# A change to a kernel

A Trainium2 kernel in raw Bass. Each change is traced through the code before it is run; then its result is given, and at the end why.

## The inputs

From the reference program:

~~~python
kernel_name = 'mk_xattn_ffn_d2_seqx_r8_ad4d0c'
~~~

The reference program's inputs, by name, type and shape:

~~~text
x: float32 [2, 512, 128]
ctx_1024: float32 [2, 77, 128]
mask_BxS2_bk0: bool [2, 77]
L0_xattn_Wq: float32 [128, 128]
L0_xattn_Wk: float32 [128, 128]
L0_xattn_Wv: float32 [128, 128]
L0_xattn_Wo: float32 [128, 128]
L0_ffn_W1: float32 [8, 512, 128]
L0_ffn_W2: float32 [8, 128, 512]
L0_ffn_Wr: float32 [8, 128]
L1_xattn_rms_scale: float32 [128]
L1_xattn_q_w: float32 [4, 128, 32]
L1_xattn_kv_w: float32 [2, 1, 128, 32]
L1_xattn_out_w: float32 [4, 32, 128]
L1_ffn_W: float32 [128, 128]
L1_ffn_Wp: float32 [32, 128]
L1_ffn_bp: float32 [32]
L1_ffn_sim: float32 [32, 4]
L1_ffn_temp: float32 [1]
L1_ffn_Wd0: float32 [1, 128]
L1_ffn_Wu0: float32 [128, 1]
L1_ffn_Wd1: float32 [2, 128]
L1_ffn_Wu1: float32 [128, 2]
L1_ffn_Wd2: float32 [4, 128]
L1_ffn_Wu2: float32 [128, 4]
L1_ffn_Wd3: float32 [8, 128]
L1_ffn_Wu3: float32 [128, 8]
~~~

## The kernel

This version passes the check below. Parts that the changes do not touch are left out, as marked.

~~~python
import concourse.bass as bass
from concourse import mybir
from contextlib import ExitStack
P = 128
B, S, D = 2, 512, 128
NT = S // P
TILES = B * NT
NQ, TQ = 4, 2
SQ = TQ * P
KC = 77
KCP = 80
H0, HD0 = 16, 8
GH = 4
G0 = H0 // GH
VS = GH * HD0
NB, BK = 3, 103
KB = (0, 103, 205)
H1, HD1 = 4, 32
E, F = 8, 512
FC = F // P
E1 = 4
RANKS = [1, 2, 4, 8]
RMAX = max(RANKS)
RSUM = E1 * RMAX
PROJ = 32
LAG = 4
NH = 6
NST = 4
NY = 3
PAIRS = FC // 2
UQ = E * PAIRS
UNITS = NQ * UQ
NEVER = -(2.0 ** 100)
CLAMP = 4.605170185988091
EULER = 2.718281828459045
def columns(*widths):
    out, at = {}, 0
    for name, n in widths:
        out[name] = slice(at, at + n)
        at += n
    return out, at
# ... lines 42 to 45 left out
W1, W1W = columns(("r", E), ("q", D), ("qrot", D), ("k", D), ("krot", D), ("v", HD1), ("o", D), ("rms", 1),
                  ("pd", PROJ + E1 + RSUM), ("base", D), ("up", D), ("bp", PROJ + E1), ("sim", E1 * PROJ), ("temp", 1))
def fused_layers(nc, x, ctx_nat, ctx_t, ctx_4, mask, c0, w0, c1, w1, up_w, down_w, out):
# ... lines 49 to 51 left out
    ALU = mybir.AluOpType
    ACT = mybir.ActivationFunctionType
    AX = mybir.AxisListType
    UH = NB * 2
    with ExitStack() as ctx:
        def sb(name, shape, dt=fp32):
            return ctx.enter_context(nc.sbuf_tensor(name, shape, dt))
        def sem(name):
            return ctx.enter_context(nc.semaphore(name))
        def sems(name, n=B):
            return [sem(f"{name}{k}") for k in range(n)]
        PS = ctx.enter_context(nc.psum_tensor("PS", [P, 8, 512], fp32))
# ... lines 64 to 67 left out
        X = sb("X", [P, TILES, D])
        Z = sb("Z", [P, TILES, D])
        stats = sb("stats", [P, TILES, 6]); mv = sb("mv", [P, TILES, 2])
        rstd = sb("rstd", [P, TILES]); ve = sb("ve", [P, TILES]); mhalf = sb("mhalf", [P, TILES]); one = sb("one", [P, 1])
        ZT = sb("ZT", [P, B * S])
# ... lines 73 to 98 left out
        OnT1, rs1, gdT = flat[:, 4 * SQ:5 * SQ], flat[:, 5 * SQ:6 * SQ], flat[0:RSUM, 6 * SQ:7 * SQ]
# ... lines 100 to 103 left out
        simn = sb("simn", [P, E1, PROJ]); sims = sb("sims", [P, E1]); tscale = sb("tscale", [P, 1])
        ld_x = sems("ld_x"); ld_id = sem("ld_id"); ld_ctx = sem("ld_ctx"); ld_ctx4 = sem("ld_ctx4"); ld_wk = sem("ld_wk"); ld_wq = sem("ld_wq"); ld_wvo = sem("ld_wvo")
        ld_c0 = sem("ld_c0"); ld_c1 = sem("ld_c1"); ld_w1 = sem("ld_w1"); ld_ctxn = sem("ld_ctxn")
        ld_mask = sem("ld_mask"); ld_up = sems("ld_up", NST); ld_down = sem("ld_down")
        dve_step = sem("dve_step"); pool_step = sem("pool_step")
        stats0_ok = sems("stats0_ok"); rstd0_ok = sems("rstd0_ok"); z0_ok = sems("z0_ok"); zt0_ps = sems("zt0_ps"); zt0_ok = sems("zt0_ok")
        stats_ok = sems("stats_ok", NQ); rstd_ok = sems("rstd_ok", NQ); z_ok = sems("z_ok", NQ); zt_ps = sems("zt_ps", NQ); zt_ok = sems("zt_ok", NQ); x_ok = sems("x_ok", NQ)
        warm_ok = sem("warm_ok"); consts = sem("consts"); idr_ok = sem("idr_ok"); kones = sem("kones")
        k_ps = sem("k_ps"); k_hi = sem("k_hi"); k2_ok = sem("k2_ok"); k_ok = sems("k_ok"); v_ps = sem("v_ps"); v_ok = sem("v_ok")
        q_ps = sems("q_ps"); q_hi = sems("q_hi"); q_raw = sem("q_raw"); q_ok = sems("q_ok")
        nat_ps = sem("nat_ps"); nat_max = sem("nat_max"); m_cat = sem("m_cat"); m_ps = sem("m_ps"); m_even = sem("m_even"); m_odd = sem("m_odd")
        sc_ps = sem("sc_ps"); exp_ok = sem("exp_ok"); pv_ok = sem("pv_ok")
        ont_ok = sem("ont_ok"); proj_ps = sem("proj_ps")
        w_hi = sem("w_hi"); w_up = sem("w_up"); z_hi = sems("z_hi", NQ); zsplit_ok = sems("zsplit_ok", NQ)
        lg_ps = sem("lg_ps"); lg_read = sem("lg_read"); margin = sem("margin"); gw_ok = sem("gw_ok")
        h_ps = sem("h_ps"); silu_ok = sem("silu_ok"); down_ok = sem("down_ok"); y_used = sem("y_used")
        c_ss = sem("c_ss"); c_rms = sem("c_rms"); mn_ok = sem("mn_ok"); mn_ps = sem("mn_ps"); mnt_ok = sem("mnt_ok")
        kv1_ps = sem("kv1_ps"); kv1_read = sem("kv1_read"); kb_ok = sem("kb_ok"); k1_ok = sem("k1_ok"); w1s_ok = sem("w1s_ok"); fill_ok = sem("fill_ok")
        q1_ps = sem("q1_ps"); q1_rot = sem("q1_rot"); q1_hi = sem("q1_hi"); q1_ok = sem("q1_ok")
        nat1_ps = sem("nat1_ps"); sub1_ok = sem("sub1_ok"); exp1_ok = sem("exp1_ok")
        tr1_ps = sem("tr1_ps"); pt1_ok = sem("pt1_ok"); pv1_ok = sem("pv1_ok")
        ont1_ok = sem("ont1_ok"); proj1_ps = sem("proj1_ps")
        sim_ss = sem("sim_ss"); sim_rn = sem("sim_rn"); g_ok = sem("g_ok"); wm_ps = sem("wm_ps"); wm_ok = sem("wm_ok"); base_ps = sem("base_ps"); t_min = sem("t_min"); t_exp = sem("t_exp")
        pd_ps = sem("pd_ps"); pss_ok = sem("pss_ok"); prn_ok = sem("prn_ok"); d_ok = sem("d_ok"); ex_ok = sem("ex_ok")
        gd_ok = sem("gd_ok"); gd_ps = sem("gd_ps"); gdt_ok = sem("gdt_ok"); f_ps = sem("f_ps")
        stored = sem("stored")
        x_d = x.rearrange("b (t p) d -> p (b t) d", p=P)
        out_d = out.rearrange("b (t p) d -> p (b t) d", p=P)
        QBANK = ((1, 2, 3, 4), (1, 2, 3, 1))
        TURN1 = (4, 5, 6, 7)
        OUT0 = (5, 5, 6, 7)
        TURN2 = (6, 6, 6, 0)
        QK = (7, 7, 7, 1)
        NAT1 = ((6, 7), (6, 7), (6, 7), (2, 3))
        PV1 = (6, 6, 6, 0)
        LASTPV = (0, 7)
        OUT1 = (7, 7, 7, 1)
        TURN3 = (5, 5, 5, 2)
        PD = (5, 5, 5, 3)
        GD = (5, 5, 6, 6)
        LAST = (5, 5, 5, 4)
        UP = (5, 5, 6, 7)
        ROUTES = (slice(0, 2), slice(2, 4), slice(4, 8))
        def quarter(q):
            return slice(q * TQ, (q + 1) * TQ)
        def columns_of(q):
            return slice(q * SQ, (q + 1) * SQ)
        def tiles(b):
            return slice(b * NT, (b + 1) * NT)
        def tokens(b):
            return slice(b * S, (b + 1) * S)
        block = ctx.enter_context(nc.Block())
        @block.sync
        def _(sp):
            def part(cols):
                return w0[:, cols]
            sp.dma_start(X[:, tiles(0), :], x_d[:, tiles(0), :]).then_inc(ld_x[0], 16)
            sp.dma_start(W0s[:, W0["q"]], part(W0["q"])).then_inc(ld_wq, 16)
            sp.dma_start(X[:, tiles(1), :], x_d[:, tiles(1), :]).then_inc(ld_x[1], 16)
            sp.dma_start(ctx4[:, :, :], ctx_4).then_inc(ld_ctx4, 16)
            sp.dma_start(W0s[:, W0["v"].start:W0["o"].stop], part(slice(W0["v"].start, W0["o"].stop))).then_inc(ld_wvo, 16)
            sp.dma_start(C1s[:, :], c1).then_inc(ld_c1, 16)
            sp.dma_start(W1s[:, :], w1).then_inc(ld_w1, 16)
            sp.dma_start(ctxn[:, :, :], ctx_nat).then_inc(ld_ctxn, 16)
            sp.dma_start(maskw[:, :], mask).then_inc(ld_mask, 16)
            for e in range(NST):
                sp.dma_start(Wst[:, e, :], up_w[e]).then_inc(ld_up[e], 16)
            for half in range(2):
                es = slice(half * E // 2, (half + 1) * E // 2)
                sp.dma_start(W2s[:, es, :, :], down_w[:, es, :, :]).then_inc(ld_down, 16)
            for e in range(NST, E):
                sp.wait_ge(w_up, e - NST + 1)
                sp.dma_start(Wst[:, e - NST, :], up_w[e]).then_inc(ld_up[e - NST], 16)
            for q in range(NQ):
                sp.wait_ge(x_ok[q], 3)
                sp.dma_start(out_d[:, quarter(q), :], X[:, quarter(q), :]).then_inc(stored, 16)
            sp.wait_ge(stored, 16 * NQ)
        @block.gpsimd
        def _(pool):
            def link(ins, count=[0]):
                count[0] += 1
                ins.then_inc(pool_step, 1)
                pool.wait_ge(pool_step, count[0])
            def inverse_root_first(b):
                pool.wait_ge(stats0_ok[b], 1)
                nc.gpsimd.tensor_tensor(rstd[:, tiles(b)], ve[:, tiles(b)], mhalf[:, tiles(b)], ALU.pow).then_inc(rstd0_ok[b], 1)
                pool.wait_ge(rstd0_ok[b], 1)
            def inverse_root(layer, q):
                pool.wait_ge(stats_ok[q], layer)
                nc.gpsimd.tensor_tensor(rstd[:, quarter(q)], ve[:, quarter(q)], mhalf[:, quarter(q)], ALU.pow).then_inc(rstd_ok[q], 1)
                pool.wait_ge(rstd_ok[q], layer)
            def split_weights(e):
                k = e % NST
                pool.wait_ge(ld_up[k], 16 * (e // NST + 1))
                nc.gpsimd.tensor_tensor(W1hi[:, e, :], Wst[:, k, :], one[:, :].broadcast_to([P, F]), ALU.mult).then_inc(w_hi, 1)
                pool.wait_ge(w_hi, e + 1)
                nc.gpsimd.tensor_tensor(W1lo[:, e, :], Wst[:, k, :], W1hi[:, e, :].bitcast(fp32), ALU.subtract).then_inc(w_up, 1)
                pool.wait_ge(w_up, e + 1)
            def proj_norms(q):
                pool.wait_ge(pss_ok, q + 1)
                nc.gpsimd.tensor_tensor(rn[:, quarter(q)], ss[:, quarter(q)], mhalf[:, quarter(q)], ALU.pow).then_inc(prn_ok, 1)
                pool.wait_ge(prn_ok, q + 1)
            def low_rank_power(q):
                pool.wait_ge(d_ok, q + 1)
                nc.gpsimd.tensor_tensor(ex[:, quarter(q), :], euler[:, :, :], ex[:, quarter(q), :], ALU.pow).then_inc(ex_ok, 1)
                pool.wait_ge(ex_ok, q + 1)
            link(nc.gpsimd.memset(mhalf[:, :], -0.5))
# ... lines 211 to 274 left out
        def _(act):
# ... lines 276 to 279 left out
            def copy(to, source):
                return nc.scalar.activation(to, source, ACT.Copy)
            def zt_first(b):
                act.wait_ge(zt0_ps[b], 1)
                copy(ZT[:, tokens(b)], PS[:, 0, :]).then_inc(zt0_ok[b], 1)
            def q_high(b, g):
                act.wait_ge(q_ps[b], g + 1)
                copy(Qaug[0:96, b, g, :], PS[0:96, QBANK[b][g], :]).then_inc(q_hi[b], 1)
                if b:
                    copy(H[32:64, g, :], PS[32:64, QBANK[b][g], :]).then_inc(q_raw, 1)
            def k_high(n):
                act.wait_ge(k_ps, n + 1)
                copy(K2[:, 2 * n:2 * n + 2, :, :].rearrange("p g b k -> p (g b k)"), PS[0:96, 6 + n, 0:2 * B * KC]).then_inc(k_hi, 1)
            def m_rows(b):
                act.wait_ge(m_ps, b + 1)
                for g in (0, 2):
                    copy(Qaug[96:P, b, g, :], PS[32 * g:32 * g + 32, 4, :]).then_inc(m_even, 1)
            def exps(b, u):
                n = UH * b + u
                act.wait_ge(sc_ps, n + 1)
                if b:
                    act.wait_ge(pv_ok, u // 2 + 1)
                bank = 2 * (n % 2)
                nc.scalar.activation(PT[:, u, :, :], PS[0:BK, bank:bank + 2, :], ACT.Exp,
                                     scale=float(HD0) ** -0.5).then_inc(exp_ok, 1)
            def z_split(q):
                act.wait_ge(zt_ps[q], 1)
                copy(Zhi[:, columns_of(q)], PS[:, TURN1[q], 0:SQ]).then_inc(z_hi[q], 1)
                copy(ZT[:, columns_of(q)], PS[:, TURN1[q], 0:SQ]).then_inc(zt_ok[q], 1)
            def key_ones(b):
                act.wait_ge(ld_c0, 16)
                copy(Kaug[96:P, b, :, :], C0s[96:P, C0["ones"]].unsqueeze(1).broadcast_to([32, G0, GH * KC])).then_inc(kones, 1)
# ... lines 312 to 331 left out
            def hidden(u):
                act.wait_ge(h_ps, u + 1)
                if u >= NH:
                    act.wait_ge(down_ok, u - NH + 1)
                nc.scalar.activation(H[:, u % NH, :], PS[:, u % 2, :], ACT.Silu).then_inc(silu_ok, 1)
            def half_tanh(n):
                act.wait_ge(margin, n + 1)
                nc.scalar.activation(gw[:, 0, ROUTES[n]], gw[:, 0, ROUTES[n]], ACT.Tanh, scale=0.5).then_inc(gw_ok, 1)
            def zt_copy(layer, q):
                act.wait_ge(zt_ps[q], layer)
                copy(ZT[:, columns_of(q)], PS[:, (TURN2, TURN3)[layer - 2][q], 0:SQ]).then_inc(zt_ok[q], 1)
            def q1_high(q):
                act.wait_ge(q1_rot, q + 1)
                copy(Q1hi[:, columns_of(q)], Qr[:, 0, :]).then_inc(q1_hi, 1)
            def exp1(q, t, n):
                act.wait_ge(rstd_ok[q], 2)
                for k in range(t, t + n):
                    act.wait_ge(sub1_ok, TQ * q + k + 1)
                    nc.scalar.activation(Pn1[:, k, :], Pn1[:, k, :], ACT.Exp, scale=rstd[:, q * TQ + k:q * TQ + k + 1]).then_inc(exp1_ok, 1)
            def turned_copy(q, t):
                act.wait_ge(tr1_ps, TQ * q + t + 1)
                if q:
                    act.wait_ge(pv1_ok, q)
                copy(PT1[:, :, t * P:(t + 1) * P], PS[0:KC, NAT1[q][t], :].rearrange("p (h n) -> p h n", h=H1)).then_inc(pt1_ok, 1)
            def low_rank_exp(q):
                act.wait_ge(d_ok, q + 1)
                nc.scalar.activation(ex[:, quarter(q), :], ex[:, quarter(q), :], ACT.Exp).then_inc(ex_ok, 1)
            def gated_down_copy(q):
                act.wait_ge(gd_ps, q + 1)
                copy(gdT, PS[0:RSUM, GD[q], 0:SQ]).then_inc(gdt_ok, 1)
            for u in range(UNITS):
                hidden(u)
# ... lines 364 to 381 left out
                if m >= 1:
                    if k == 5:
                        zt_copy(2, m - 1)
                    if k == 8:
                        q1_high(m - 1)
# ... lines 387 to 389 left out
                        turned_copy(m - 1, 0)
                        turned_copy(m - 1, 1)
                if m >= 2:
                    if k == 6:
                        zt_copy(3, m - 2)
                    if k == 13:
                        gated_down_copy(m - 2)
            nc.scalar.preload_act_table(ACT.Exp)
            zt_copy(2, 3)
            zt_copy(3, 2)
            exp1(3, 0, TQ)
            turned_copy(3, 0)
            turned_copy(3, 1)
            gated_down_copy(2)
            low_rank_exp(2)
            zt_copy(3, 3)
            low_rank_exp(3)
            gated_down_copy(3)
        @block.vector
        def _(dve):
            def link(ins, count=[0]):
                count[0] += 1
                ins.then_inc(dve_step, 1)
                dve.wait_ge(dve_step, count[0])
            def moments(span, layer, done):
                for t in range(span.start, span.stop):
                    last = nc.vector.bn_stats(stats[:, t, :], X[:, t, :])
                link(last)
                for t in range(span.start, span.stop):
                    last = nc.vector.bn_aggr(mv[:, t, :], stats[:, t, :])
                link(last)
                e1, e2 = 1e-5, 1e-6
                a, c = (HD1 * (1.0 + e2), HD1 * e1 * e2) if layer == 2 else (1.0, e1)
                nc.vector.tensor_scalar(ve[:, span], mv[:, span, 1], a, c, ALU.mult, ALU.add).then_inc(done, 1)
            def scaled(span, done):
                for t in range(span.start, span.stop):
                    last = nc.vector.tensor_scalar(Z[:, t, :], X[:, t, :], mv[:, t, 0:1], rstd[:, t:t + 1],
                                                   ALU.subtract, ALU.mult)
                last.then_inc(done, 1)
            def stats_first(b):
                dve.wait_ge(ld_x[b], 16)
                moments(tiles(b), 0, stats0_ok[b])
            def apply_first(b):
                dve.wait_ge(rstd0_ok[b], 1)
                scaled(tiles(b), z0_ok[b])
            def norm_stats(layer, q):
                if layer == 2:
                    dve.wait_ge(y_used, E * (q + 1))
                else:
                    dve.wait_ge(x_ok[q], 1 + layer // 3)
                moments(quarter(q), layer, stats_ok[q])
            def norm_apply(layer, q):
                dve.wait_ge(rstd_ok[q], layer)
                scaled(quarter(q), z_ok[q])
            def add_to_x(q, bank, at):
                nc.vector.tensor_tensor(X[:, quarter(q), :], PS[:, bank, at:at + SQ].rearrange("p (t d) -> p t d", d=D),
                                        X[:, quarter(q), :], ALU.add).then_inc(x_ok[q], 1)
            def k_low(n):
                dve.wait_ge(k_hi, n + 1)
                lo = K2[64:96, 2 * n:2 * n + 2, :, :].rearrange("p g b k -> p (g b k)")
                nc.vector.tensor_tensor(lo, PS[64:96, 6 + n, 0:2 * B * KC], lo.bitcast(fp32), ALU.subtract).then_inc(k2_ok, 1)
            def k_spread():
                dve.wait_ge(k2_ok, 2)
                dve.wait_ge(ld_c0, 16)
                nc.vector.tensor_tensor(Kaug[0:96, 0, :, :].rearrange("p g (i k) -> p g i k", i=GH), K2[:, :, 0, :].bitcast(fp32).unsqueeze(2).broadcast_to([96, G0, GH, KC]),
                                        C0s[0:96, C0["block"]].rearrange("p (i k) -> p i k", i=GH).unsqueeze(1).broadcast_to([96, G0, GH, KC]), ALU.mult).then_inc(k_ok[0], 1)
            def v_blocks(b):
                dve.wait_ge(v_ps, b + 1)
                nc.vector.tensor_tensor(V2[:, b, :, :, :], PS[0:BK, (0, 6)[b], 0:NB * D].rearrange("p (j g v) -> p j g v", j=NB, g=G0),
                                        C0s[0:BK, C0["vmask"]].rearrange("p (j v) -> p j v", j=NB).unsqueeze(2).broadcast_to([BK, NB, G0, VS]), ALU.mult).then_inc(v_ok, 1)
            def q_low(g):
                dve.wait_ge(q_hi[0], g + 1)
                lo = Qaug[32:64, 0, g, :]
                nc.vector.tensor_tensor(lo, PS[32:64, QBANK[0][g], :], lo.bitcast(fp32), ALU.subtract).then_inc(q_ok[0], 1)
            def nat_first(n):
                t, gp = n // 2, n % 2
                bank = (6, 4)[n % 2]
                dve.wait_ge(nat_ps, n + 1)
                nc.vector.tensor_reduce(negm[:, 0, t, 2 * gp:2 * gp + 2, :],
                                        PS[:, bank:bank + 2, 0:GH * KC].rearrange("p g (i k) -> p g i k", i=GH),
                                        AX.X, ALU.max, negate=True).then_inc(nat_max, 1)
            def nat_second(n):
                dve.wait_ge(nat_ps, 8 + n + 1)
                nc.vector.tensor_reduce(negm[:, 1, n // G0, n % G0, :], PS[:, 4 + n % 2, 0:GH * KC].rearrange("p (i k) -> p i k", i=GH),
                                        AX.X, ALU.max, negate=True).then_inc(nat_max, 1)
            def max_parts(b):
                dve.wait_ge(nat_max, (8, 24)[b])
                dve.wait_ge(consts, 1)
                parts = mcat[:, b, :, :].rearrange("p t (g c) -> p t g c", g=G0)
                link(nc.vector.tensor_copy(parts[:, :, :, 0:GH], negm[:, b, :, :, :]))
                nc.vector.tensor_tensor(parts[:, :, :, GH:2 * GH], negm[:, b, :, :, :], parts[:, :, :, 0:GH].bitcast(fp32), ALU.subtract).then_inc(m_cat, 1)
            def m_rows_odd(b):
                dve.wait_ge(m_ps, b + 1)
                for g in (1, 3):
                    nc.vector.tensor_copy(Qaug[96:P, b, g, :], PS[32 * g:32 * g + 32, 4, :]).then_inc(m_odd, 1)
            def normalise(q):
                dve.wait_ge(pv_ok, NB * (q // 2 + 1))
                if q >= 2:
                    dve.wait_ge(proj_ps, q - 1)
                half = slice(q % 2 * SQ, (q % 2 + 1) * SQ)
                link(nc.vector.reciprocal(rsum[:, half], PS[:, 7, half]))
                nc.vector.tensor_tensor(OnT[:, half], PS[:, 6, half], rsum[:, half], ALU.mult).then_inc(ont_ok, 1)
            def z_low(q):
                dve.wait_ge(z_hi[q], 1)
                dve.wait_ge(zt_ok[q], 1)
                nc.vector.tensor_tensor(Zlo[:, columns_of(q)], ZT[:, columns_of(q)], Zhi[:, columns_of(q)].bitcast(fp32),
                                        ALU.subtract).then_inc(zsplit_ok[q], 1)
            def first_residual(q):
                dve.wait_ge(proj_ps, q + 1)
                add_to_x(q, OUT0[q], (q == 1) * SQ)
            def centre_weights():
                dve.wait_ge(wm_ps, 1)
                for n, cols in enumerate((slice(W1["q"].start, W1["qrot"].stop), slice(W1["pd"].start, W1["base"].stop))):
                    width = cols.stop - cols.start
                    last = nc.vector.tensor_tensor(W1s[:, cols], W1s[:, cols], PS[:, 5, n * 2 * D:n * 2 * D + width], ALU.subtract)
                last.then_inc(wm_ok, 1)
            def context_norms():
                dve.wait_ge(ld_ctxn, 16)
                link(nc.vector.tensor_tensor(mn[:, :, :], ctxn[:, :, :], ctxn[:, :, :], ALU.mult))
                link(nc.vector.reduce_sum(cstat[:, :], mn[:, :, :], AX.X))
                nc.vector.tensor_scalar(cstat[:, :], cstat[:, :], 1.0 / D, 1e-6, ALU.mult, ALU.add).then_inc(c_ss, 1)
            def temperature():
                dve.wait_ge(ld_w1, 16)
                nc.vector.tensor_scalar_min(tscale[:, :], W1s[:, W1["temp"]], CLAMP).then_inc(t_min, 1)
            def weights_second():
                dve.wait_ge(ld_w1, 16)
                sim = W1s[:, W1["sim"]].rearrange("p (e n) -> p e n", e=E1)
                link(nc.vector.tensor_tensor(simq[:, :, :], sim, sim, ALU.mult))
                link(nc.vector.reduce_sum(sims[:, :], simq[:, :, :], AX.X))
                nc.vector.tensor_scalar_max(sims[:, :], sims[:, :], 1e-24).then_inc(sim_ss, 1)
                link(nc.vector.tensor_scalar_add(W1s[:, W1["rms"]], W1s[:, W1["rms"]], 1.0))
                weights = W1s[:, W1["q"].start:W1["v"].stop]
                nc.vector.tensor_scalar(weights, weights, W1s[:, W1["rms"]], None, ALU.mult).then_inc(w1s_ok, 1)
            def mask_rows():
                dve.wait_ge(ld_mask, 16)
                link(nc.vector.tensor_copy(keep[:, :, :], maskw[:, :].bitcast(u8).rearrange("p (b k) -> p b k", b=B)[:, :, 0:KC]))
                link(nc.vector.memset(onesf[:, :], 1.0))
                link(nc.vector.tensor_copy(onesr[0:1, :], onesf[:, :]))
                nc.vector.tensor_scalar(fill[0:1, :, :].rearrange("p b (i k) -> p b i k", i=H1), keep[:, :, :].unsqueeze(2).broadcast_to([1, B, H1, KC]),
                                        -1.0, -NEVER, ALU.add, ALU.mult).then_inc(fill_ok, 1)
            def context_rows():
                dve.wait_ge(c_rms, 1)
                for b in range(B):
                    last = nc.vector.tensor_scalar(mn[:, b, :], ctxn[:, b, :], crms[:, b:b + 1], None, ALU.mult)
                last.then_inc(mn_ok, 1)
            def prepare_keys():
                dve.wait_ge(kv1_ps, 1)
                nc.vector.tensor_copy(V1[:, :, :], PS[0:KC, 5, 2 * B * KC:2 * B * KC + B * HD1].rearrange("p (b d) -> p b d", b=B))
                dve.wait_ge(ld_c1, 16)
                for n, table in enumerate(("kcos", "ksin")):
                    last = nc.vector.tensor_tensor(Kr[:, n, :, :], PS[:, 5, n * B * KC:(n + 1) * B * KC].rearrange("p (b k) -> p b k", b=B),
                                                   C1s[:, C1[table]].unsqueeze(1).broadcast_to([P, B, KC]), ALU.mult)
                last.then_inc(kv1_read, 1)
            def directions():
                dve.wait_ge(sim_rn, 1)
                dve.wait_ge(t_exp, 1)
                dve.wait_ge(wm_ok, 1)
                link(nc.vector.tensor_scalar(sims[:, :], sims[:, :], tscale[:, :], None, ALU.mult))
                link(nc.vector.tensor_tensor(simn[:, :, :], W1s[:, W1["sim"]].rearrange("p (e n) -> p e n", e=E1),
                                             sims[:, :].unsqueeze(2).broadcast_to([P, E1, PROJ]), ALU.mult))
                start = W1["pd"].start
                link(nc.vector.tensor_tensor(simq[:, :, :], W1s[:, start:start + PROJ].unsqueeze(1).broadcast_to([P, E1, PROJ]), simn[:, :, :], ALU.mult))
                link(nc.vector.reduce_sum(W1s[:, start + PROJ:start + PROJ + E1], simq[:, :, :], AX.X))
                link(nc.vector.tensor_tensor(simq[:, :, :], W1s[:, W1["bp"].start:W1["bp"].start + PROJ].unsqueeze(1).broadcast_to([P, E1, PROJ]), simn[:, :, :], ALU.mult))
                nc.vector.reduce_sum(W1s[:, W1["bp"].stop - E1:W1["bp"].stop], simq[:, :, :], AX.X).then_inc(g_ok, 1)
            nc.vector.memset(warm[:, :].bitcast(fp32), 0.0).then_inc(warm_ok, 1)
            stats_first(0)
# ... lines 557 to 589 left out
            def logits_copy(n):
                dve.wait_ge(lg_ps, n + 1)
                ts = ROUTES[n]
                nc.vector.tensor_copy(Lg[:, ts, :], PS[:, 5, 0:(ts.stop - ts.start) * E].rearrange("p (t e) -> p t e", e=E)).then_inc(lg_read, 1)
                dve.wait_ge(lg_read, n + 1)
# ... lines 595 to 597 left out
                def bc(ap):
                    return ap.unsqueeze(2).broadcast_to([P, nt, E])
# ... lines 600 to 609 left out
            def weigh(n):
                ts = ROUTES[n]
                def bc(ap):
                    return ap.unsqueeze(2).broadcast_to([P, ts.stop - ts.start, E])
                dve.wait_ge(gw_ok, n + 1)
                nc.vector.tensor_scalar(gw[:, 1, ts], gw[:, 0, ts], -0.5, 0.5, ALU.mult, ALU.add)
                link(nc.vector.tensor_scalar(gw[:, 0, ts], gw[:, 0, ts], 0.5, 0.5, ALU.mult, ALU.add))
                g = gate[:, ts, :]
                nc.vector.tensor_tensor(g, pick[:, 0, ts, :], bc(gw[:, 0, ts]), ALU.mult)
                link(nc.vector.tensor_tensor(tie[:, ts, :], pick[:, 1, ts, :], bc(gw[:, 1, ts]), ALU.mult))
                link(nc.vector.tensor_tensor(g, g, tie[:, ts, :], ALU.add))
            def gated(n):
                q, e = n // E, n % E
                dve.wait_ge(down_ok, PAIRS * (n + 1))
                if n:
                    dve.wait_ge(y_used, n)
                for k in range(TQ):
                    t = q * TQ + k
                    last = nc.vector.scalar_tensor_tensor(X[:, t, :], PS[:, 2 + n % NY, k * P:(k + 1) * P], gate[:, t, e:e + 1], X[:, t, :],
                                                          ALU.mult, ALU.add)
                last.then_inc(y_used, 1)
            def rotate(q):
                dve.wait_ge(q1_ps, q + 1)
                at = q % 2 * S
                link(nc.vector.tensor_tensor(Qr[:, :, :].rearrange("p n s -> p (n s)"), PS[:, QK[q], :], C1s[:, C1["rope"].start + at:C1["rope"].start + at + S], ALU.mult))
                nc.vector.tensor_tensor(Qr[:, 0, :], Qr[:, 0, :], Qr[:, 1, :], ALU.add).then_inc(q1_rot, 1)
            def q1_low(q):
                dve.wait_ge(q1_hi, q + 1)
                nc.vector.tensor_tensor(Q1lo[:, columns_of(q)], Qr[:, 0, :], Q1hi[:, columns_of(q)].bitcast(fp32), ALU.subtract).then_inc(q1_ok, 1)
            def subtract_max(q, t):
                dve.wait_ge(nat1_ps, TQ * q + t + 1)
                if q:
                    dve.wait_ge(tr1_ps, TQ * q)
                got = PS[:, NAT1[q][t], 0:H1 * KC].rearrange("p (i k) -> p i k", i=H1)
                most = mx1[:, TQ * q + t, :]
                link(nc.vector.tensor_reduce(most, got, AX.X, ALU.max))
                nc.vector.tensor_tensor(Pn1[:, t, :].rearrange("p (i k) -> p i k", i=H1), got,
                                        most.unsqueeze(2).broadcast_to([P, H1, KC]), ALU.subtract).then_inc(sub1_ok, 1)
            def normalise1(q):
                dve.wait_ge(pv1_ok, q + 1)
                if q:
                    dve.wait_ge(proj1_ps, q)
                link(nc.vector.reciprocal(rs1, PS[:, PV1[q], SQ:2 * SQ]))
                nc.vector.tensor_tensor(OnT1, PS[:, PV1[q], 0:SQ], rs1, ALU.mult).then_inc(ont1_ok, 1)
            def last_normalise(t):
                dve.wait_ge(pv1_ok, 3 + t + 1)
                if t == 0:
                    dve.wait_ge(proj1_ps, 3)
                at = slice(t * P, (t + 1) * P)
                link(nc.vector.reciprocal(rs1[:, at], PS[:, LASTPV[t], SQ + t * P:SQ + (t + 1) * P]))
                nc.vector.tensor_tensor(OnT1[:, at], PS[:, LASTPV[t], at], rs1[:, at], ALU.mult).then_inc(ont1_ok, 1)
            def residual1(q):
                dve.wait_ge(proj1_ps, (q + 1, 5)[q // 3])
                add_to_x(q, OUT1[q], 0)
            def bc4(ap):
                return ap.unsqueeze(2).broadcast_to([P, TQ, E1])
            def projected(q):
                w = PROJ + RSUM + E1
                if q < NQ - 1:
                    return PS[:, PD[q], 0:TQ * (w + D)].rearrange("p (t c) -> p t c", t=TQ)
                return PS[:, PD[q], SQ:SQ + TQ * w].rearrange("p (t c) -> p t c", t=TQ)
            def lengths(q):
                dve.wait_ge(pd_ps, q + 1)
                ts = quarter(q)
                dve.wait_ge(rstd_ok[q], 3)
                dve.wait_ge(g_ok, 1)
                for k in range(TQ):
                    t = q * TQ + k
                    last = nc.vector.scalar_tensor_tensor(pj[:, t, :], projected(q)[:, k, 0:PROJ + E1], rstd[:, t:t + 1], W1s[:, W1["bp"]], ALU.mult, ALU.add)
                link(last)
                link(nc.vector.tensor_tensor(sq[:, :, :], pj[:, ts, 0:PROJ], pj[:, ts, 0:PROJ], ALU.mult))
                link(nc.vector.reduce_sum(ss[:, ts], sq[:, :, :], AX.X))
                nc.vector.tensor_scalar_max(ss[:, ts], ss[:, ts], 1e-24).then_inc(pss_ok, 1)
            def choose_one(q):
                ts = quarter(q)
                link(nc.vector.reduce_max(mx[:, ts], lg[:, ts, :], AX.X))
                nc.vector.tensor_tensor(ex[:, ts, :], lg[:, ts, :], bc4(mx[:, ts]), ALU.subtract)
                link(nc.vector.tensor_tensor(eq[:, ts, :], lg[:, ts, :], bc4(mx[:, ts]), ALU.is_equal))
                link(nc.vector.tensor_tensor(eq[:, ts, :], eq[:, ts, :], C1s[:, C1["tie4"]].unsqueeze(1).broadcast_to([P, TQ, E1]), ALU.mult))
                link(nc.vector.reduce_max(mx[:, ts], eq[:, ts, :], AX.X))
                link(nc.vector.tensor_tensor(eq[:, ts, :], eq[:, ts, :], bc4(mx[:, ts]), ALU.is_equal))
                nc.vector.tensor_tensor(dn[:, ts, :].rearrange("p t (e r) -> p t e r", e=E1),
                                        projected(q)[:, :, PROJ + E1:PROJ + E1 + RSUM].rearrange("p t (e r) -> p t e r", e=E1),
                                        eq[:, ts, :].unsqueeze(3).broadcast_to([P, TQ, E1, RMAX]), ALU.mult).then_inc(gd_ok, 1)
            def margins(q):
                ts = quarter(q)
                dve.wait_ge(gd_ok, q + 1)
                dve.wait_ge(prn_ok, q + 1)
                nc.vector.tensor_tensor(ex[:, ts, :], ex[:, ts, :], bc4(rn[:, ts]), ALU.mult).then_inc(d_ok, 1)
            def weights_one(q):
                ts = quarter(q)
                dve.wait_ge(ex_ok, q + 1)
                link(nc.vector.reduce_sum(lw[:, ts], ex[:, ts, :], AX.X))
                link(nc.vector.reciprocal(lw[:, ts], lw[:, ts]))
                link(nc.vector.tensor_tensor(lw[:, ts], lw[:, ts], rstd[:, ts], ALU.mult))
            def base_residual(q):
                if q < NQ - 1:
                    dve.wait_ge(pd_ps, q + 1)
                    dve.wait_ge(rstd_ok[q], 3)
                else:
                    dve.wait_ge(base_ps, 1)
                for k in range(TQ):
                    t = q * TQ + k
                    row = projected(q)[:, k, PROJ + RSUM + E1:] if q < NQ - 1 else PS[:, LAST[q], k * P:(k + 1) * P]
                    last = nc.vector.scalar_tensor_tensor(X[:, t, :], row, rstd[:, t:t + 1], X[:, t, :], ALU.mult, ALU.add)
                link(last)
            def finish(q):
                dve.wait_ge(f_ps, q + 1)
                for k in range(TQ):
                    t = q * TQ + k
                    last = nc.vector.scalar_tensor_tensor(X[:, t, :], PS[:, UP[q], k * P:(k + 1) * P], lw[:, t:t + 1], X[:, t, :],
                                                          ALU.mult, ALU.add)
                last.then_inc(x_ok[q], 1)
            norm_apply(1, 1)
            logits_copy(0)
# ... lines 725 to 773 left out
            for m in range(2, NQ):
# ... lines 775 to 793 left out
                gated(E * m + 5)
                finish(r)
                gated(E * m + 6)
                normalise1(p)
            gated(E * NQ - 1)
            residual1(2)
            norm_stats(3, 2)
            norm_stats(2, 3)
            rotate(3)
            lengths(2)
            subtract_max(3, 0)
            subtract_max(3, 1)
            choose_one(2)
            margins(2)
            base_residual(2)
            last_normalise(0)
            last_normalise(1)
            weights_one(2)
            residual1(3)
            norm_stats(3, 3)
            finish(2)
            lengths(3)
            choose_one(3)
            margins(3)
            base_residual(3)
            weights_one(3)
            finish(3)
        @block.tensor
        def _(pe):
            def transposes_first(b):
                pe.wait_ge(z0_ok[b], 1)
                for t in range(NT):
                    last = nc.tensor.transpose(PS[:, 0, t * P:(t + 1) * P], Z[:, b * NT + t, :], ident)
                last.then_inc(zt0_ps[b], 1)
            def transposes(layer, q):
                if layer == 1:
                    pe.wait_ge(z_ok[q], 1)
                elif layer == 2:
                    pe.wait_ge(y_used, E * (q + 1))
                else:
                    pe.wait_ge(x_ok[q], 2)
                bank = (TURN1, TURN2, TURN3)[layer - 1][q]
                if layer == 1 and q == 1:
                    pe.wait_ge(lg_read, 1)
                if layer == 1 and q == 0:
                    pe.wait_ge(m_even, 4)
                    pe.wait_ge(m_odd, 4)
                if layer == 2 and q == 0:
                    pe.wait_ge(z_hi[2], 1)
                    pe.wait_ge(zt_ok[2], 1)
                if layer == 2 and 1 <= q < 3:
                    pe.wait_ge(ont1_ok, q)
                if layer == 3 and 1 <= q < 3:
                    pe.wait_ge(x_ok[q - 1], 3)
                if layer == 3 and q == 0:
                    pe.wait_ge(lg_read, 3)
                for t in range(TQ):
                    last = nc.tensor.transpose(PS[:, bank, t * P:(t + 1) * P], (Z if layer == 1 else X)[:, q * TQ + t, :], ident)
                last.then_inc(zt_ps[q], 1)
            def idle_turns(n, bank):
                for _ in range(n):
                    nc.tensor.matmul(PS[:, bank, :], warm[:, 0:P], warm[:, :], start=True, stop=True)
            def q_proj(b, g):
                pe.wait_ge(zt0_ok[b], 1)
                if b:
                    pe.wait_ge(q_ok[0], g + 1)
                    if g == 3:
                        pe.wait_ge(q_raw, 1)
                nc.tensor.matmul(PS[0:96, QBANK[b][g], :], W0s[:, W0["q"]][:, 96 * g:96 * g + 96],
                                 ZT[:, tokens(b)], start=True, stop=True).then_inc(q_ps[b], 1)
            def nat_first(n):
                t, gp = n // 2, n % 2
# ... lines 866 to 876 left out
            def nat_second(n):
                t, g = n // G0, n % G0
                if n == 0:
                    pe.wait_ge(k_ok[1], 1)
                    pe.wait_ge(q_ok[1], G0)
                    pe.wait_ge(m_even, 2)
                    pe.wait_ge(m_odd, 2)
                if n >= 2:
                    pe.wait_ge(nat_max, 8 + n - 1)
                nc.tensor.matmul(PS[:, 4 + n % 2, 0:GH * KC], Qaug[0:96, 1, g, t * P:(t + 1) * P],
                                 Kaug[0:96, 1, g, :], start=True, stop=True).then_inc(nat_ps, 1)
            def max_rows(b):
                pe.wait_ge(m_cat, b + 1)
                pe.wait_ge(idr_ok, 1)
                for t in range(NT):
                    last = nc.tensor.matmul(PS[:, 4, t * P:(t + 1) * P], mcat[:, b, t, :], identr[:, :], start=True, stop=True)
                last.then_inc(m_ps, 1)
            def v_proj(b):
                if b == 0:
                    pe.wait_ge(zt0_ok[1], 1)
                    pe.wait_ge(ld_wvo, 16)
                    pe.wait_ge(ld_ctx4, 16)
                else:
                    pe.wait_ge(nat_max, 7)
                for j in range(NB):
                    last = nc.tensor.matmul(PS[0:BK, (0, 6)[b], j * D:(j + 1) * D], ctx4[:, b, KB[j]:KB[j] + BK], W0s[:, W0["v"]],
                                            start=True, stop=True)
                last.then_inc(v_ps, 1)
# ... lines 905 to 921 left out
            def weighted_values(b, j):
                pe.wait_ge(exp_ok, UH * b + 2 * j + 2)
                if j == 0:
                    pe.wait_ge(v_ok, 2)
                    if b:
                        pe.wait_ge(ont_ok, 2)
                for g in range(G0):
                    nc.tensor.matmul(PS[VS * g:VS * (g + 1), 6, :], V2[:, b, j, g, :], PT[:, 2 * j + g // 2, g % 2, :],
                                     start=(j == 0), stop=(j == NB - 1))
            def sums(b, j):
                for g in range(G0):
                    last = nc.tensor.matmul(PS[VS * g:VS * (g + 1), 7, :], C0s[0:BK, C0["vmask"].start + j * VS:C0["vmask"].start + (j + 1) * VS],
                                            PT[:, 2 * j + g // 2, g % 2, :], start=(j == 0), stop=(j == NB - 1))
                last.then_inc(pv_ok, 1)
            def values(b, j):
                weighted_values(b, j)
                sums(b, j)
            def out_proj(q):
                pe.wait_ge(ont_ok, (q + 1, 4)[q // 2])
                if q == 1:
                    pe.wait_ge(x_ok[0], 1)
                for t in range(TQ):
                    c = (q == 1) * SQ + t * P
                    last = nc.tensor.matmul(PS[:, OUT0[q], c:c + P], OnT[:, (q % 2 * TQ + t) * P:(q % 2 * TQ + t + 1) * P], W0s[:, W0["o"]],
                                            start=True, stop=True)
                last.then_inc(proj_ps, 1)
            def router(n):
                ts = ROUTES[n]
                for q in range(ts.start // TQ, ts.stop // TQ):
                    pe.wait_ge(zt_ok[q], 1)
                for k in range(ts.stop - ts.start):
                    t = ts.start + k
                    last = nc.tensor.matmul(PS[:, 5, k * E:(k + 1) * E], ZT[:, t * P:(t + 1) * P], W1s[:, W1["r"]], start=True, stop=True)
                last.then_inc(lg_ps, 1)
            def turned_context():
                pe.wait_ge(mn_ok, 1)
                for b in range(B):
                    last = nc.tensor.transpose(PS[:, 5, b * KC:(b + 1) * KC], mn[:, b, :], ident[0:KC, 0:KC])
                last.then_inc(mn_ps, 1)
            def context_keys():
                pe.wait_ge(w1s_ok, 1)
                pe.wait_ge(mnt_ok, 1)
                for n, name in enumerate(("k", "krot")):
                    nc.tensor.matmul(PS[:, 5, n * B * KC:(n + 1) * B * KC], W1s[:, W1[name]], mnT[:, :, :].rearrange("p b k -> p (b k)"), start=True, stop=True)
                at = 2 * B * KC
                for b in range(B):
                    last = nc.tensor.matmul(PS[0:KC, 5, at + b * HD1:at + (b + 1) * HD1], mnT[:, b, :], W1s[:, W1["v"]], start=True, stop=True)
                last.then_inc(kv1_ps, 1)
            def weight_means():
                pe.wait_ge(w1s_ok, 1)
                pe.wait_ge(consts, 1)
                pe.wait_ge(kv1_read, 1)
                for n, cols in enumerate((slice(W1["q"].start, W1["qrot"].stop), slice(W1["pd"].start, W1["base"].stop))):
                    width = cols.stop - cols.start
                    last = nc.tensor.matmul(PS[:, 5, n * 2 * D:n * 2 * D + width], mean[:, :], W1s[:, cols], start=True, stop=True)
                last.then_inc(wm_ps, 1)
# ... lines 978 to 1070 left out
            def down(u):
                n, e, pair = u // PAIRS, u % UQ // PAIRS, u % PAIRS
                pe.wait_ge(silu_ok, u + 1)
                if pair == 0 and n >= NY:
                    pe.wait_ge(y_used, n - NY + 1)
                for i in range(2):
                    for t in range(TQ):
                        last = nc.tensor.matmul(PS[:, 2 + n % NY, t * P:(t + 1) * P], H[:, u % NH, i * SQ + t * P:i * SQ + (t + 1) * P], W2s[:, e, 2 * pair + i, :],
                                                start=(pair == 0 and i == 0 and t == 0), stop=(pair == PAIRS - 1 and i == 1 and t == TQ - 1))
                last.then_inc(down_ok, 1)
            def q1_proj(q):
                pe.wait_ge(zt_ok[q], 2)
                pe.wait_ge(wm_ok, 1)
                if 1 <= q < 3:
                    pe.wait_ge(x_ok[q - 1], 2)
                for n, name in enumerate(("q", "qrot")):
                    last = nc.tensor.matmul(PS[:, QK[q], n * SQ:(n + 1) * SQ], W1s[:, W1[name]], ZT[:, columns_of(q)], start=True, stop=True)
                last.then_inc(q1_ps, 1)
            def nat1(q):
# ... lines 1090 to 1096 left out
                for t in range(TQ):
# ... lines 1098 to 1103 left out
                    else:
                        nc.tensor.matmul(to, Qr[:, 0, t * P:(t + 1) * P], Kb[:, b, :, :].rearrange("p i k -> p (i k)"), start=True, stop=False)
                    nc.tensor.matmul(to, onesr[:, :], fill[:, b, :], start=False, stop=True).then_inc(nat1_ps, 1)
            def turn(q, t):
                pe.wait_ge(exp1_ok, TQ * q + t + 1)
                for h in range(H1):
                    last = nc.tensor.transpose(PS[0:KC, NAT1[q][t], h * P:(h + 1) * P], Pn1[:, t, h * KC:(h + 1) * KC], ident)
                last.then_inc(tr1_ps, 1)
            def values1(q):
                pe.wait_ge(pt1_ok, TQ * (q + 1))
                for column in range(2):
                    for h in range(H1):
                        last = nc.tensor.matmul(PS[HD1 * h:HD1 * (h + 1), PV1[q], column * SQ:(column + 1) * SQ], (V1[:, q // 2, :], ones1[:, :])[column], PT1[:, h, :],
                                                start=True, stop=True)
                last.then_inc(pv1_ok, 1)
            def last_values(t):
                pe.wait_ge(pt1_ok, TQ * 3 + t + 1)
                for column in range(2):
                    for h in range(H1):
                        last = nc.tensor.matmul(PS[HD1 * h:HD1 * (h + 1), LASTPV[t], column * SQ + t * P:column * SQ + (t + 1) * P],
                                                (V1[:, 1, :], ones1[:, :])[column], PT1[:, h, t * P:(t + 1) * P], start=True, stop=True)
                last.then_inc(pv1_ok, 1)
            def last_out1(t):
                pe.wait_ge(ont1_ok, 3 + t + 1)
                nc.tensor.matmul(PS[:, OUT1[3], t * P:(t + 1) * P], OnT1[:, t * P:(t + 1) * P], W1s[:, W1["o"]], start=True, stop=True).then_inc(proj1_ps, 1)
            def out1_proj(q):
                pe.wait_ge(ont1_ok, q + 1)
                for t in range(TQ):
                    last = nc.tensor.matmul(PS[:, OUT1[q], t * P:(t + 1) * P], OnT1[:, t * P:(t + 1) * P], W1s[:, W1["o"]], start=True, stop=True)
                last.then_inc(proj1_ps, 1)
            def projections(q):
                pe.wait_ge(zt_ok[q], 3)
                pe.wait_ge(g_ok, 1)
                w, at, cols = PROJ + RSUM + E1, SQ, W1["pd"]
                if q < NQ - 1:
                    w, at, cols = w + D, 0, slice(W1["pd"].start, W1["base"].stop)
                for t in range(TQ):
                    last = nc.tensor.matmul(PS[:, PD[q], at + t * w:at + (t + 1) * w], ZT[:, q * SQ + t * P:q * SQ + (t + 1) * P], W1s[:, cols], start=True, stop=True)
                last.then_inc(pd_ps, 1)
            def gated_down_rows(q):
                pe.wait_ge(gd_ok, q + 1)
                for t in range(TQ):
                    last = nc.tensor.transpose(PS[0:RSUM, GD[q], t * P:(t + 1) * P], dn[:, q * TQ + t, :], ident)
                last.then_inc(gd_ps, 1)
            def base_product(q):
                for t in range(TQ):
                    last = nc.tensor.matmul(PS[:, LAST[q], t * P:(t + 1) * P], ZT[:, q * SQ + t * P:q * SQ + (t + 1) * P], W1s[:, W1["base"]], start=True, stop=True)
                last.then_inc(base_ps, 1)
            def last_product(q):
                pe.wait_ge(gdt_ok, q + 1)
                for t in range(TQ):
                    last = nc.tensor.matmul(PS[:, UP[q], t * P:(t + 1) * P], gdT[:, t * P:(t + 1) * P], W1s[0:RSUM, W1["up"]], start=True, stop=True)
                last.then_inc(f_ps, 1)
            def keep_clock(n, bank=4):
                for _ in range(n):
                    nc.tensor.matmul(PS[:, bank, :], identr[:, :], W1hi[:, 0, :], start=True, stop=True)
# ... lines 1160 to 1219 left out
            transposes(3, 2)
            q1_proj(3)
            projections(2)
            keep_clock(1)
            nat1(3)
            keep_clock(4)
            turn(3, 0)
            turn(3, 1)
            last_values(0)
            last_values(1)
            gated_down_rows(2)
            keep_clock(2)
            last_out1(0)
            last_product(2)
            last_out1(1)
            keep_clock(2)
            transposes(3, 3)
            keep_clock(2)
            projections(3)
            base_product(3)
            keep_clock(6, 1)
            gated_down_rows(3)
            last_product(3)
def kernel(**inputs):
    import numpy as np
    import concourse.bacc as bacc
    from concourse.bass_utils import run_bass_kernel_spmd as run
    a = {k: np.asarray(v) for k, v in inputs.items()}
    f4 = np.float32
    def pack(cols, width, **parts):
        out = np.zeros((P, width), f4)
        for name, (row, part) in parts.items():
            out[row:row + part.shape[0], cols[name]] = part
        return out
    row = np.arange(P)
    def block_mask(rows, per, heads):
        m = np.zeros((rows, heads, KC), f4)
        m[np.arange(rows), (np.arange(rows) // per) % heads, :] = 1
        return m.reshape(rows, -1)
# ... lines 1259 to 1271 left out
    def rope(pos):
        rad = pos.astype(f4)[None, :] / timescale[:, None]
        sin, cos = np.sin(rad), np.cos(rad)
        return np.tile(np.concatenate([cos, cos]), (H1, 1)), np.tile(np.concatenate([-sin, sin]), (H1, 1))
# ... lines 1276 to 1278 left out
    c1 = pack(C1, C1W, rope=(0, rope_q), kcos=(0, kcos), ksin=(0, ksin), block=(0, block_mask(P, HD1, H1)),
              tie8=(0, np.tile(np.arange(E, 0, -1, dtype=f4), (P, 1))), tie4=(0, np.tile(np.arange(E1, 0, -1, dtype=f4), (P, 1))))
    def thrice(w):
        w = w.T.reshape(D, G0, 1, GH * HD0)
        return np.broadcast_to(w, (D, G0, 3, GH * HD0)).reshape(D, -1)
# ... lines 1284 to 1292 left out
    w1 = pack(W1, W1W, r=(0, a["L0_ffn_Wr"].T), q=(0, qw.reshape(D, -1)), qrot=(0, qw[:, :, swap].reshape(D, -1)),
              k=(0, np.tile(kw, (1, H1))), krot=(0, np.tile(kw[:, swap], (1, H1))), v=(0, a["L1_xattn_kv_w"][1, 0]),
              o=(0, a["L1_xattn_out_w"].reshape(D, D)), rms=(0, a["L1_xattn_rms_scale"][:, None]),
              pd=(0, np.concatenate([a["L1_ffn_Wp"].T, np.zeros((D, E1), f4), downs], 1)), base=(0, a["L1_ffn_W"].T), up=(0, ups),
              bp=(0, np.tile(np.concatenate([a["L1_ffn_bp"], np.zeros(E1, f4)]), (P, 1))), sim=(0, np.tile(a["L1_ffn_sim"].T.reshape(1, -1), (P, 1))),
              temp=(0, np.tile(a["L1_ffn_temp"], (P, 1))))
# ... lines 1299 to 1302 left out
    arrays = {
        "x": a["x"], "ctx_nat": a["ctx_1024"].transpose(1, 0, 2), "ctx_t": a["ctx_1024"].transpose(2, 0, 1).reshape(D, B * KC),
        "ctx_4": np.tile(a["ctx_1024"].transpose(2, 0, 1), (1, 1, GH)),
# ... lines 1306 to 1310 left out
    args = [nc.dram_tensor(n, v.shape, mybir.dt.from_np(v.dtype), kind="ExternalInput").ap() for n, v in arrays.items()]
    args.append(nc.dram_tensor("out", (B, S, D), mybir.dt.float32, kind="ExternalOutput").ap())
# ... lines 1313 to 1315 left out
~~~

## The check

Each version is built for the chip and then run in the instruction-level simulator with its race detector on. The run must end, and the outputs must be finite and agree with the reference within bounds. A version can fail by a data race, a semaphore race, a deadlock, NaN or inf, wrong values, a read of memory that it has not written, or a refusal by the build. The simulator fills memory that was never written with NaN and refuses most reads of bytes that still belong to an earlier tile.

## Change 1, to the kernel above

~~~diff
--- before.py
+++ after.py
@@ -122,7 +122,7 @@
         q1_ps = sem("q1_ps"); q1_rot = sem("q1_rot"); q1_hi = sem("q1_hi"); q1_ok = sem("q1_ok")
         nat1_ps = sem("nat1_ps"); sub1_ok = sem("sub1_ok"); exp1_ok = sem("exp1_ok")
         tr1_ps = sem("tr1_ps"); pt1_ok = sem("pt1_ok"); pv1_ok = sem("pv1_ok")
-        ont1_ok = sem("ont1_ok"); proj1_ps = sem("proj1_ps")
+        ont1_ok = sem("ont1_ok"); proj1_ps = sem("proj1_ps"); turned_ps = sem("turned_ps")
         sim_ss = sem("sim_ss"); sim_rn = sem("sim_rn"); g_ok = sem("g_ok"); wm_ps = sem("wm_ps"); wm_ok = sem("wm_ok"); base_ps = sem("base_ps"); t_min = sem("t_min"); t_exp = sem("t_exp")
         pd_ps = sem("pd_ps"); pss_ok = sem("pss_ok"); prn_ok = sem("prn_ok"); d_ok = sem("d_ok"); ex_ok = sem("ex_ok")
         gd_ok = sem("gd_ok"); gd_ps = sem("gd_ps"); gdt_ok = sem("gdt_ok"); f_ps = sem("f_ps")
@@ -137,6 +137,7 @@
         NAT1 = ((6, 7), (6, 7), (6, 7), (2, 3))
         PV1 = (6, 6, 6, 0)
         LASTPV = (0, 7)
+        LASTOUT, TURNEDOUT = (1, 5), 2
         OUT1 = (7, 7, 7, 1)
         TURN3 = (5, 5, 5, 2)
         PD = (5, 5, 5, 3)
@@ -175,7 +176,7 @@
                 sp.wait_ge(w_up, e - NST + 1)
                 sp.dma_start(Wst[:, e - NST, :], up_w[e]).then_inc(ld_up[e - NST], 16)
             for q in range(NQ):
-                sp.wait_ge(x_ok[q], 3)
+                sp.wait_ge(x_ok[q], (3, 2)[q // 3])
                 sp.dma_start(out_d[:, quarter(q), :], X[:, quarter(q), :]).then_inc(stored, 16)
             sp.wait_ge(stored, 16 * NQ)
         @block.gpsimd
@@ -402,7 +403,6 @@
             turned_copy(3, 1)
             gated_down_copy(2)
             low_rank_exp(2)
-            zt_copy(3, 3)
             low_rank_exp(3)
             gated_down_copy(3)
         @block.vector
@@ -659,8 +659,23 @@
                 link(nc.vector.reciprocal(rs1[:, at], PS[:, LASTPV[t], SQ + t * P:SQ + (t + 1) * P]))
                 nc.vector.tensor_tensor(OnT1[:, at], PS[:, LASTPV[t], at], rs1[:, at], ALU.mult).then_inc(ont1_ok, 1)
             def residual1(q):
-                dve.wait_ge(proj1_ps, (q + 1, 5)[q // 3])
+                dve.wait_ge(proj1_ps, q + 1)
                 add_to_x(q, OUT1[q], 0)
+            def last_residual(t):
+                dve.wait_ge(proj1_ps, 3 + t + 1)
+                k = 3 * TQ + t
+                add = nc.vector.tensor_tensor(X[:, k, :], PS[:, LASTOUT[t], 0:P], X[:, k, :], ALU.add)
+                link(add)
+                return nc.vector.bn_stats(stats[:, k, :], X[:, k, :])
+            def last_stats(stat):
+                link(stat)
+                for t in range(3 * TQ, 4 * TQ):
+                    last = nc.vector.bn_aggr(mv[:, t, :], stats[:, t, :])
+                link(last)
+                nc.vector.tensor_scalar(ve[:, quarter(3)], mv[:, quarter(3), 1], 1.0, 1e-5, ALU.mult, ALU.add).then_inc(stats_ok[3], 1)
+            def turned_residual():
+                dve.wait_ge(turned_ps, TQ)
+                nc.vector.tensor_tensor(ZT[:, columns_of(3)], PS[:, TURNEDOUT, 0:SQ], ZT[:, columns_of(3)], ALU.add).then_inc(zt_ok[3], 1)
             def bc4(ap):
                 return ap.unsqueeze(2).broadcast_to([P, TQ, E1])
             def projected(q):
@@ -808,14 +823,15 @@
             base_residual(2)
             last_normalise(0)
             last_normalise(1)
+            last_residual(0)
+            last_stats(last_residual(1))
+            turned_residual()
             weights_one(2)
-            residual1(3)
-            norm_stats(3, 3)
-            finish(2)
             lengths(3)
             choose_one(3)
             margins(3)
             base_residual(3)
+            finish(2)
             weights_one(3)
             finish(3)
         @block.tensor
@@ -1125,7 +1141,8 @@
                 last.then_inc(pv1_ok, 1)
             def last_out1(t):
                 pe.wait_ge(ont1_ok, 3 + t + 1)
-                nc.tensor.matmul(PS[:, OUT1[3], t * P:(t + 1) * P], OnT1[:, t * P:(t + 1) * P], W1s[:, W1["o"]], start=True, stop=True).then_inc(proj1_ps, 1)
+                nc.tensor.matmul(PS[:, LASTOUT[t], 0:P], OnT1[:, t * P:(t + 1) * P], W1s[:, W1["o"]], start=True, stop=True).then_inc(proj1_ps, 1)
+                nc.tensor.matmul(PS[:, TURNEDOUT, t * P:(t + 1) * P], W1s[:, W1["o"]], OnT1[:, t * P:(t + 1) * P], start=True, stop=True).then_inc(turned_ps, 1)
             def out1_proj(q):
                 pe.wait_ge(ont1_ok, q + 1)
                 for t in range(TQ):
@@ -1232,9 +1249,7 @@
             last_out1(0)
             last_product(2)
             last_out1(1)
-            keep_clock(2)
-            transposes(3, 3)
-            keep_clock(2)
+            keep_clock(4)
             projections(3)
             base_product(3)
             keep_clock(6, 1)
~~~

### Trace

1. The diff, hunk by hunk.
- New semaphore `turned_ps`.
- New `LASTOUT, TURNEDOUT = (1, 5), 2`, naming PSUM banks 1, 5 and 2.
- The store of quarter 3 waits `x_ok[3]` at 2 instead of 3.
- ACT loses `zt_copy(3, 3)`, which waited `zt_ps[3]` and incremented `zt_ok[3]`.
- DVE: `residual1` loses its q=3 case. `last_residual`, `last_stats` and `turned_residual` are new and touch X, stats, mv, ve, `ZT[:, columns_of(3)]`, `stats_ok[3]` and `zt_ok[3]`.
- DVE tail: `residual1(3)` and `norm_stats(3, 3)` go, the new calls enter, and `finish(2)` moves from before `lengths(3)` to after `base_residual(3)`.
- PE `last_out1(t)`: the output goes to bank 1 or 5, and a swapped product goes to bank 2.
- PE tail: `transposes(3, 3)` goes and the clock fillers are merged into `keep_clock(4)` on bank 4.

2. Do the counts of `x_ok[3]` still work? `first_residual(3)` gives 1. `residual1(3)` gave 2 and is gone, and `last_residual` increments only `dve_step`. `finish(3)` now gives 2, so the store at 2 comes after the last write of X tiles 6 and 7. The waits at `x_ok[3]` of 2 in `norm_stats(3,3)` and `transposes(3,3)` are removed with their callers.

3. Counts of `zt_ok[3]`: `z_split(3)` gives 1, `zt_copy(2, 3)` gives 2, and `turned_residual` gives 3. `projections(3)` waits `pe.wait_ge(zt_ok[q], 3)`. Could the DVE increment overtake ACT's second? `q1_proj(3)` on PE waits 2 before the last_out1 products, and DVE waits `turned_ps` at 2. The increments are ordered.

4. Is the value right? `transposes(2, 3)` turns X itself, so ZT holds the old X transposed. The new product has `W1s[:, W1["o"]]` stationary and OnT1 moving, giving [D, tokens], the transpose of the ordinary output projection. The sum is the new X transposed, which `transposes(3, 3)` used to produce. Both operands keep the pairing of the old product with roles swapped, and the output is fp32 in PSUM. ZT was last read by `q1_proj(3)`, earlier on PE; the Trainium skill's TensorE page says MATMULs complete in program order, so `turned_ps` at 2 covers that read.

5. Statistics. `last_residual(0)` waits `proj1_ps` at 4, adds tile 6, links, and issues bn_stats. `last_residual(1)` waits 5, adds tile 7, links, and its bn_stats is linked inside `last_stats`. Tile 6's bn_stats comes before both linked instructions on the in-order DVE queue. bn_aggr is linked before ve is written, and `stats_ok[3]` becomes 3 after layers 1 and 2. The factors 1.0 and 1e-5 equal the layer 3 branch of `moments`. The Pool caller of `inverse_root(3, 3)` lies in left-out lines and is unchanged.

6. Bank 1, `last_out1(0)`: earlier users are `q1_proj(3)` and the DVE read in `rotate(3)`. PE waits `ont1_ok` at 4, from `last_normalise(0)`, which follows `rotate(3)` and its linked read. Afterwards `keep_clock(6, 1)` writes bank 1, but `projections(3)` ahead of it waits `zt_ok[3]` at 3, after the linked add that read bank 1. No conflict remains in bank 1.

7. Bank 5, `last_out1(1)`: `projections(2)` filled it and `base_residual(2)` reads it, ending in `link(last)`. PE waits `ont1_ok` at 5, from `last_normalise(1)`, after that link. `zt_copy(3, 2)` on ACT read it before `projections(2)` could start. Later PE work uses banks 4, 3, 1, 6 and 7, so DVE's read of bank 5 stands alone.

8. Bank 2: `turn(3, 0)` wrote it and `turned_copy(3, 0)` read it. `last_values(0)` waits `pt1_ok` at 7, which is that copy. DVE reads the bank only once both swapped products are in, by `dve.wait_ge(turned_ps, TQ)`. Each `start=True` clears bits and not data, so columns 0:128 survive the second product.

9. The moved `finish(2)`. It reads `PS[:, UP[q], k * P:(k + 1) * P]` with UP[2] = 6: bank 6, columns 0:256, partitions 0 to 127. `last_product(2)` writes these. Who writes bank 6 next? `gated_down_rows(3)` transposes into `PS[0:RSUM, GD[q], t * P:(t + 1) * P]` with GD[3] = 6 and RSUM = 4*8 = 32: partitions 0 to 31, columns 0:256. The same bytes are hit.

10. What orders that write after the read? PE's only wait there is `pe.wait_ge(gd_ok, q + 1)`, value 4, incremented at the end of `choose_one(3)`. Before the change DVE ran `finish(2)`, `lengths(3)`, `choose_one(3)`, so 4 implied that bank 6 had been read. Now DVE runs `lengths(3)`, `choose_one(3)`, `margins(3)`, `base_residual(3)`, `finish(2)`. The increment comes before the read.

11. Could another wait stand in? Between `last_out1(1)` and `gated_down_rows(3)` PE waits `zt_ok[3]` at 3 and `g_ok` at 1, both before `finish(2)`. No PE wait on `x_ok[2]` at 3 exists: in `transposes` that wait has `1 <= q < 3` and looks at q-1, so it reaches `x_ok[1]` at most. In the other direction, `finish(2)` waits `f_ps` at 3, already met by `last_product(2)`, and `base_residual(3)` waits `base_ps`, incremented before `gated_down_rows(3)`. Neither side waits for the other.

12. On the likely timing, PE has finished `base_product(3)` and the fillers and starts its two transposes when `gd_ok` is 4, while DVE still has `margins(3)`, with its wait on `prn_ok`, and two `base_residual` operations. Partitions 0 to 31 of bank 6 are then overwritten before or during the read. ACT's `gated_down_copy(3)` also reads bank 6 next to DVE's read; the Trainium skill's PSUM page makes two engines on one bank and quadrant at once a collision, reads against reads included.

13. Is there a deadlock that comes first? `weights_one(2)` waits `ex_ok` at 3; ACT reaches `low_rank_exp(2)` after `gated_down_copy(2)`, fed by `gated_down_rows(2)`. `low_rank_exp(3)` waits `d_ok` at 4 from `margins(3)`, ahead of `gated_down_copy(3)`. The chain closes without a cycle.

14. Weighing: the new semaphores, values and banks 1, 5 and 2 hold. The fault is in bank 6: the unordered pair PE `gated_down_rows(3)` against DVE `finish(2)`, and with it ACT's `gated_down_copy(3)` next to the same DVE read. It exists on every schedule, and the race detector should report it before any comparison of outputs. Wrong values would be only its consequence. The forecast is a data race.

Verdict before the run: it fails with a data race (chance of passing: 4 in 100).

### Result

The version failed with a data race.

~~~text
PsumBankConflict: PSUM bank conflict (core 0): DVE READ(PS) and the earlier PE WRITE(PS) both use PSUM bank 6, partitions 0-31, and nothing orders them: the earlier instruction is PE instruction #1012 and engine DVE is only synchronized with PE instructions through #1004.
Prior Instruction I-2770 :  PE Matmult out=[dt.float32@PS_set+3200:[[4096, 32], [1, 128]]] in=[dt.float32@C0s_set:[[840, 128], [1, 128]], dt.float32@dn_set+224:[[256, 128], [1, 32]]] start_tensor_calc=True stop_tensor_calc=True is_transpose=True tile_size=(128, 32) tile_position=(0, 0)  update:S[gd_ps]++1
Current Instruction I-1390 : DVE TensorScalarPtr wait:S[f_ps]>=3 out=[dt.float32@X_set+512:[[1024, 128], [1, 128]]] in=[dt.float32@PS_set+3072:[[4096, 128], [1, 128]], dt.float32@lw_set+4:[[8, 128], [1, 1]], dt.float32@X_set+512:[[1024, 128], [1, 128]]] op0=AluOpType.mult reverse0=False op1=AluOpType.add reverse1=False apply_transpose=False is_tensor_scalar_addr=False is_scalar_tensor_tensor=True is_tensor_tensor_scan=False negate_second_output=False 
~~~

## Trying a fix

Steps 9 to 11 found this fault. PE `#1012` is the second transpose of `gated_down_rows(3)`, at 3200 = 6*512 + 128; the DVE read at 3072 is `finish(2)`. A repair must order the pair or separate their banks; `GD[3]` = 7 leaves the moved `finish(2)` alone.

~~~diff
--- before.py
+++ after.py
@@ -142,5 +142,5 @@
         TURN3 = (5, 5, 5, 2)
         PD = (5, 5, 5, 3)
-        GD = (5, 5, 6, 6)
+        GD = (5, 5, 6, 7)
         LAST = (5, 5, 5, 4)
         UP = (5, 5, 6, 7)
~~~

Bank 6 gets no write after `last_product(2)`. In bank 7, `last_normalise(1)` is the last DVE reader, and `ont1_ok` at 5 in `last_out1(1)` orders the transposes after it. `gated_down_copy(3)` uses the new bank too, and `last_product(3)` overwrites it only after `gdt_ok` at 4. `f_ps` may reach 4 before `finish(2)` waits for 3, but both increments are in PE order, so that is safe. The remaining risk is a fault hidden in the other new operations. Chance of passing: 92 in 100.

The patched version passed the check.

The run confirms that with `GD[3]` = 7 the check reports nothing; the patched version was not run on a chip. The patch cures the fault without a new wait and keeps the moved `finish(2)`. "`last_normalise(1)` is the last DVE reader" of bank 7 holds only up to the transposes: `finish(3)` reads that bank later, through `UP[3]` = 7, after `f_ps` at 4. A wait on `x_ok[2]` at 3 in `gated_down_rows(3)` would also order the pair.

## Why change 1 failed

The deciding rule, from the message and the Trainium skill's PSUM page, is that two engines on one bank and quadrant must be ordered. Before the change, `finish(2)` stood before `lengths(3)`, so `gd_ok` at 4 implied that bank 6 had been read.

A chip could be harmed: columns 0:256 of partitions 0-31 can be overwritten before `finish(2)` reads them, and an overlap in time is a bank collision. The chip case is not run.

The trace in hindsight. The forecast of a data race was right. Steps 9 to 11 decided it, and they hold. The part of step 5 on the Pool caller of `inverse_root(3, 3)` rests on left-out lines, and step 12's order of arrival was an estimate; the message confirms that the PE write came first in the simulator. Step 12 also named ACT's `gated_down_copy(3)` beside DVE's read in bank 6; no run reported that pair, and the patched version lacks it because the copy then reads bank 7. The patched version's pass also supports the closures on banks 1, 5 and 2, the `x_ok[3]` and `zt_ok[3]` counts and the absence of deadlock, in the simulator only.

To carry over. When a PSUM read is moved later on its engine, list the semaphore increments it now follows, and check whether another engine's next access to that bank relied on one of them to know that the read was done.
